# A change to a kernel

A Trainium2 kernel in raw Bass. Each change is traced through the code before it is run; then its result is given, and at the end why.

## The inputs

From the reference program:

~~~python
kernel_name = 'mk_xattn_ffn_d4_seqx_r8_3d7530'
~~~

The reference program's inputs, by name, type and shape:

~~~text
x: float32 [64, 64, 128]
ctx_1024: float32 [64, 64, 128]
L0_xattn_Wq: float32 [128, 128]
L0_xattn_bq: float32 [128]
L0_xattn_Wk: float32 [128, 128]
L0_xattn_bk: float32 [128]
L0_xattn_Wv: float32 [128, 128]
L0_xattn_bv: float32 [128]
L0_xattn_Wo: float32 [128, 128]
L0_xattn_bo: float32 [128]
L0_ffn_router_w: float32 [8, 128]
L0_ffn_expert_w1: float32 [8, 512, 128]
L0_ffn_expert_b1: float32 [8, 512]
L0_ffn_expert_w2: float32 [8, 128, 512]
L0_ffn_expert_b2: float32 [8, 128]
L1_xattn_Wq: float32 [128, 128]
L1_xattn_bq: float32 [128]
L1_xattn_Wk: float32 [128, 128]
L1_xattn_bk: float32 [128]
L1_xattn_Wv: float32 [128, 128]
L1_xattn_bv: float32 [128]
L1_xattn_Wo: float32 [128, 128]
L1_xattn_bo: float32 [128]
L1_ffn_router_w: float32 [16, 128]
L1_ffn_router_b: float32 [16]
L1_ffn_w1: float32 [16, 128, 512]
L1_ffn_b1: float32 [16, 512]
L1_ffn_w2: float32 [16, 512, 128]
L1_ffn_b2: float32 [16, 128]
L2_xattn_igate_w: float32 [8, 384]
L2_xattn_igate_b: float32 [8]
L2_xattn_fgate_w: float32 [8, 384]
L2_xattn_fgate_b: float32 [8]
L2_xattn_out_w: float32 [128]
L2_ffn_Wr: float32 [8, 128]
L2_ffn_W1: float32 [8, 128, 512]
L2_ffn_b1: float32 [8, 512]
L2_ffn_W2: float32 [8, 512, 128]
L2_ffn_b2: float32 [8, 128]
L2_ffn_fw1: float32 [128, 512]
L2_ffn_fb1: float32 [512]
L2_ffn_fw2: float32 [512, 128]
L2_ffn_fb2: float32 [128]
L3_xattn_Wq: float32 [128, 128]
L3_xattn_bq: float32 [128]
L3_xattn_Wk: float32 [128, 128]
L3_xattn_bk: float32 [128]
L3_xattn_Wv: float32 [128, 128]
L3_xattn_bv: float32 [128]
L3_xattn_Wo: float32 [128, 128]
L3_xattn_bo: float32 [128]
L3_ffn_w1: float32 [512, 128]
L3_ffn_conv_w: float32 [512, 1, 3]
L3_ffn_conv_b: float32 [512]
L3_ffn_w2: float32 [128, 512]
~~~

## The kernel

This version passes the check below. Parts that the changes do not touch are left out, as marked.

~~~python
import numpy as np
from contextlib import ExitStack
import concourse.bass as bass
from concourse import mybir
FP32 = mybir.dt.float32
BF16 = mybir.dt.bfloat16
F16 = mybir.dt.float16
I32 = mybir.dt.int32
U32 = mybir.dt.uint32
ALU = mybir.AluOpType
ACT = mybir.ActivationFunctionType
AX = mybir.AxisListType
B, S, C = 64, 64, 128
TOK = B * S
P = 128
TILES = TOK // P
GT = 4
GROUP = GT * P
NG = TILES // GT
PAIRS = GT
LN_EPS = 1e-5
# ... lines 22 to 27 stand in the diff
    def done(self, instruction):
        self.n += 1
# ... lines 30 to 32 left out
    def step(self, instruction):
        self.done(instruction)
        self.sync()
class Kit:
    def __init__(self, nc, A, ctx):
        self.nc, self.A = nc, A
        sb = lambda name, shape, dt=FP32: ctx.enter_context(nc.sbuf_tensor(name, shape, dt))
        self.X = sb("residual", [P, TILES, C])
        self.token = sb("token", [P, TILES])
        self.experts_in = ctx.enter_context(nc.semaphore("experts_in"))
# ... lines 43 to 48 stand in the diff
        self.ones = sb("ones", [P, P])
        self.not_earlier = sb("not_earlier", [P, P])
        self.iota = sb("iota", [P, P])
        self.ones16, self.not_earlier16 = sb("ones16", [P, P], F16), sb("not_earlier16", [P, P], F16)
        self.gate = sb("gate", [P, TOP_K, TILES])
        self.iota_by = sb("iota_by", [P, P, GT * TOP_K], F16)
        self.token_by = sb("token_by", [P, TILES, TOP_K], F16)
        self.slot_back = sb("slot_back", [P, TILES, TOP_K], I32)
    def passed(self, engine):
        engine.sem_inc(self.marks, 1)
def scoped(nc, stack, tag):
    sb = lambda name, shape, dt=FP32: stack.enter_context(nc.sbuf_tensor(f"{tag}_{name}", shape, dt))
    ps = lambda name, shape, dt=FP32: stack.enter_context(nc.psum_tensor(f"{tag}_{name}", shape, dt))
# ... lines 62 to 67 left out
    def sem(name):
        taken.append(nc.alloc_semaphore(name=f"{tag}_{name}"))
        return taken[-1]
# ... lines 71 to 84 left out
class Inputs:
    def __init__(self, kit, sem):
        self.kit, self.ident_in, self.loaded = kit, sem("ident_in"), sem("loaded")
        self.x_in = [sem(f"x_in{g}") for g in range(NG)]
    def load_x(self, sp, groups):
        x = self.kit.A["x"].rearrange("(t p) c -> p t c", p=P)
        for g in groups:
            sp.dma_start(self.kit.X[:, g * GT:(g + 1) * GT, :], x[:, g * GT:(g + 1) * GT, :]).then_inc(self.x_in[g], 16)
    def load_constants(self, sp):
        kit, A = self.kit, self.kit.A
# ... lines 95 to 99 left out
        kit, nc = self.kit, self.kit.nc
# ... lines 101 to 105 left out
class Fetched:
    RING = 2 * GT
    def __init__(self, kit, tag, sb, sem):
        self.kit, self.nc, self.rows_there = kit, kit.nc, MOES[tag].tiles * P
        self.rows = sb("rows", [P, self.RING, TOP_K, C])
        self.halved, self.added = sem("halved"), sem("added")
        self.here = [sem(f"here{i}") for i in range(self.RING)]
    def fetch(self, pool, f):
        slot = f % self.RING
        if f >= self.RING:
            pool.wait_ge(self.added, (f - self.RING) // 2 + 1)
# ... lines 117 to 120 left out
    def add(self, v, pair):
# ... lines 122 to 131 left out
        ins.then_inc(self.added, 1)
def mha(kit, tag, experts=None, ahead=None, ternary=None):
    nc, A = kit.nc, kit.A
    H, DH = 16, C // 16
    HH, HP, VW = H // 2, H // 2, 2 * DH + 2
# ... lines 137 to 152 stand in the diff
        O, OT = [sb(f"O{i}", [P, HP, 2, DH]) for i in range(2)], sb("OT", [C, P])
        ysb = [sb(f"ysb{i}", [P, C]) for i in range(2)]
        p_s = [ps(f"p_s{i}", [P, H * S]) for i in range(2)]
        p_j, p_t, p_o, p_y = (ps(n, [P, 512]) for n in ("p_j", "p_t", "p_o", "p_y"))
# ... lines 157 to 162 stand in the diff
            sem(n) for n in "s_ps mx_ready d_ready t_ps pT_ready o_ps rs_ready o_ready oT_ps oT_ready y_ps y_out y_added".split())
        X = kit.X
        results = Fetched(kit, experts, sb, sem) if experts else None
        inputs = None if experts else Inputs(kit, sem)
# ... lines 167 to 169 left out
        tile = lambda j: 0 <= j < TILES
        group_at = lambda n, lead: (n + lead) // GT if (n + lead) % GT == 0 and 0 <= (n + lead) // GT < NG else None
# ... lines 172 to 185 stand in the diff
        keys_there = lambda g: 16 * (H * (g // 2 + 1) - (0 if g % 2 else BY_POOL))
        @block.sync
        def _(sp):
            column = lambda n: A[f"{tag}_{n}"].rearrange("(c a) -> c a", a=1)
            if inputs:
                inputs.load_x(sp, range(1))
            def context(g):
                s = g % 2
                if g >= 2:
                    sp.wait_ge(v_ps, g - 1)
                sp.dma_start(cT[s][:, :], A["ctxT"][:, g * GROUP:(g + 1) * GROUP]).then_inc(ctx_in[s], 16)
            def keys(g):
# ... lines 198 to 228 stand in the diff
        def _(pool):
            def roots(g):
                pool.wait_ge(var_ready, g + 1)
                if g >= 1:
# ... lines 233 to 239 stand in the diff
            def add_y(j):
                pool.wait_ge(bo_added, j // GT + 1)
                pool.wait_ge(y_out, j + 1)
# ... lines 243 to 249 stand in the diff
                    nc.gpsimd.memset(Km[1][:, :, :], 0.0).then_inc(keys_blank[1], 1)
                for g in due(n, "rooted"):
                    roots(g)
                if inputs and n == -GT:
                    pool.wait_ge(kT_ready, 1)
                    pool.wait_ge(keys_blank[0], 1)
# ... lines 256 to 262 stand in the diff
                if inputs and n == 2 * GT:
                    inputs.lay_out(pool)
# ... lines 265 to 267 left out
        def _(act):
            def copy_y(j):
# ... lines 270 to 272 left out
                nc.scalar.activation(ysb[j % 2][:, :], p_y[:, P:P + C], ACT.Copy).then_inc(y_out, 1)
            def exponential(j, h):
                act.wait_ge(t_ps, 2 * j + h + 1)
                if h == 0 and j >= 1:
                    act.wait_ge(o_ps, j)
                nc.scalar.activation(PT[:, h * 512:(h + 1) * 512], p_t[:, :], ACT.Exp, scale=SCALE).then_inc(pT_ready, 1)
            def turned(j):
# ... lines 280 to 282 left out
                nc.scalar.activation(OT[:, :], p_y[:, 0:P], ACT.Identity, bias=bias["bv"][:, :]).then_inc(oT_ready, 1)
            def keys(g):
                act.wait_ge(k_ps, g + 1)
                if g >= 2:
                    act.wait_ge(keys_in[g % 2], keys_there(g - 2))
                nc.scalar.activation(KT[g % 2][:, :], p_j[:, :], ACT.Identity, bias=bias["bk"][:, :]).then_inc(kT_ready, 1)
            def values(g):
                if g == 0:
                    act.wait_ge(v_blank, 3)
                act.wait_ge(v_ps, g + 1)
                if g >= V_RING:
                    act.wait_ge(o_ps, GT * (g - V_RING) + GT)
                slots = V2[:, g % V_RING * NB:(g % V_RING + 1) * NB].rearrange("p (t e) i c -> p t e i c", e=2)
                for e in range(2):
                    for a in range(2):
                        ins = nc.scalar.activation(slots[a * S:(a + 1) * S, :, e, :, a * DH:(a + 1) * DH],
                                                   p_j[e * S:(e + 1) * S, :].rearrange("p (t i c) -> p t i c", t=GT, c=2 * DH)[:, :, :, a * DH:(a + 1) * DH], ACT.Copy)
                ins.then_inc(v_ready, 1)
            def normalised(g, half):
# ... lines 302 to 307 left out
                if half == 1:
                    ins.then_inc(xn_ready, 1)
            def rows_turned(g):
# ... lines 311 to 313 left out
                nc.scalar.activation(xnT[:, :], (p_j if g else p_t)[:, :], ACT.Copy).then_inc(xnT_ready, 1)
            def queries(g):
                act.wait_ge(q_ps, g + 1)
                if g >= 2:
                    act.wait_ge(s_ps, GT * (g - 2) + GT)
# ... lines 319 to 340 stand in the diff
                for g in due_keys(n):
                    keys(g)
                for g in due(n, "turned"):
# ... lines 344 to 350 stand in the diff
                        normalised(g, half)
        @block.vector
        def _(v):
            po = p_o[:, 0:HP * VW].rearrange("p (i c) -> p i c", c=VW)
# ... lines 355 to 364 left out
            def inverse_sums(j):
                v.wait_ge(o_ps, j + 1)
                nc.vector.reciprocal(rs[:, j % 2, :, :], po[:, :, 2 * DH:VW]).then_inc(rs_ready, 1)
            def weighted(j):
# ... lines 369 to 371 left out
                nc.vector.tensor_tensor(O[j % 2][:, :, :, :], po[:, :, 0:2 * DH].rearrange("p i (a c) -> p i a c", c=DH),
                                        rs[:, j % 2, :, :].unsqueeze(3).to_broadcast([P, HP, 2, DH]), ALU.mult).then_inc(o_ready, 1)
            def statistics(g):
                if inputs:
                    v.wait_ge(inputs.x_in[g], 16)
                else:
                    v.wait_ge(results.added, 2 * g + 2)
# ... lines 379 to 391 left out
            def shifts(g):
                v.wait_ge(rstd_ready, g + 1)
                if g >= 1:
                    v.wait_ge(xn_ready, g)
                nc.vector.scalar_tensor_tensor(shift[:, :], mv[:, :, 0], -1.0, rstd[:, :], ALU.mult, ALU.mult).then_inc(shift_ready, 1)
            def blank_keys(i):
                nc.vector.memset(Km[i][:, :, :], 0.0).then_inc(keys_blank[i], 1)
            if inputs:
# ... lines 400 to 410 stand in the diff
                    inverse_sums(n - 1)
# ... lines 412 to 417 left out
                for g in due(n, "centred"):
                    shifts(g)
                if results:
# ... lines 421 to 430 left out
        def _(pe):
            def scores(j):
                g, t = j // GT, j % GT
                if t == 0:
                    if BY_POOL and g == 0:
                        pe.wait_ge(first_keys_in, 16 * BY_POOL)
                    pe.wait_ge(keys_in[g % 2], keys_there(g))
                    pe.wait_ge(qT_ready, g + 1)
                if j >= 2:
                    pe.wait_ge(d_ready, j - 1)
                for b in range(2):
                    for r in range(2):
                        half = slice(r * S, (r + 1) * S)
                        ins = nc.tensor.matmul(p_s[j % 2][b * S:(b + 1) * S, r * 512:(r + 1) * 512], QT[g % 2][half, t * P + b * S:t * P + (b + 1) * S],
                                               Km[g % 2][half, :, (t * 2 + b) * S:(t * 2 + b + 1) * S], start=True, stop=True)
# ... lines 446 to 452 stand in the diff
                if weights and j + 1 == WEIGH_AT + weights.SUMMED:
                    weights.total(pe, p_o)
                for h in range(2):
                    pe.wait_ge(pT_ready, 2 * j + h + 1)
                    for i in range(4 * h, 4 * h + 4):
                        for b in range(2):
                            ins = nc.tensor.matmul(p_o[b * S:(b + 1) * S, i * VW:(i + 1) * VW], PT[:, i * P + b * S:i * P + (b + 1) * S],
                                                   V2[:, g % V_RING * NB + t * 2 + b, i, :], start=True, stop=True)
                ins.then_inc(o_ps, 1)
            def output(j):
                pe.wait_ge(oT_ready, j + 1)
                nc.tensor.matmul(p_y[:, P:P + C], OT[:, :], W["Wo"][:, :], start=True, stop=True).then_inc(y_ps, 1)
# ... lines 465 to 476 left out
            def keys(g):
# ... lines 478 to 480 left out
                if g >= 2:
                    pe.wait_ge(qT_ready, g)
# ... lines 483 to 489 stand in the diff
                ins.then_inc(v_ps, 1)
# ... lines 491 to 497 stand in the diff
                    ins = nc.tensor.transpose((p_j if g else p_t)[:, j * P:(j + 1) * P], xn[:, j, :], kit.ident[:, :])
                ins.then_inc(xT_ps, 1)
# ... lines 500 to 507 stand in the diff
                    weigh(n - 1)
# ... lines 509 to 512 left out
                for g in due(n, "asked"):
                    queries(g)
                if tile(n - 2):
# ... lines 516 to 522 stand in the diff
                if tile(n):
                    turn(n, 1)
class Moe:
    def __init__(self, routed, cap, fallback, gates):
        self.routed, self.cap, self.fallback, self.gates = routed, cap, fallback, gates
        self.experts = routed + fallback
        most = TOK * TOP_K // P + self.experts - 1
        self.tiles = most + most % 2
MOES = {
    "L0_ffn": Moe(8, None, 0, "probs_sum"),
# ... lines 533 to 537 left out
        sb, _, _ = scoped(kit.nc, st, tag + "_w")
        E = MOES[tag].experts
        kit.W1, kit.W2 = sb("w1", [C, E, FF]), sb("w2", [P, E, FK, C])
        kit.B1, kit.B2 = sb("b1", [P, E, FK]), sb("b2", [P, E, C])
        mix()
        moe(kit, tag)
def load_experts(kit, engine, tag, part=0, parts=1):
    A, E = kit.A, MOES[tag].experts
# ... lines 546 to 553 left out
def moe(kit, tag):
    nc = kit.nc
    with ExitStack() as st:
        sb, _, _ = scoped(nc, st, tag)
        r = Route()
        r.top = sb("top", [P, TILES, 8])
        r.values = r.top[:, :, 0:TOP_K]
        r.kept, r.weight, r.spread, r.spill = sb("kept", [P, 2, TILES]), sb("weight", [P, 2, TILES]), sb("spread", [P, TILES, MOES[tag].routed]), sb("spill", [P, TILES])
# ... lines 562 to 567 left out
        r.tile_expert = sb("tile_expert", [1, MOES[tag].tiles], I32)
        route(kit, tag, r)
# ... lines 570 to 575 stand in the diff
    E, R, T, Q = m.experts, m.routed, TILES, GT * TOP_K
    with ExitStack() as st:
        sb, ps, sem = scoped(nc, st, tag + "_r")
# ... lines 579 to 583 left out
        xn, xT = sb("xn", [P, T, C]), [sb(f"xT{i}", [C, GROUP]) for i in range(2)]
# ... lines 585 to 590 left out
        at = [pos, tot]
        sl, far, back, over = sb("sl", [P, 2, T]), sb("far", [P, 2, T]), sb("back", [P, 2, T]), sb("over", [P, T])
# ... lines 593 to 596 left out
        p_x, p_l = [ps(f"p_x{i}", [P, GROUP]) for i in range(2)], [ps(f"p_l{i}", [P, 512]) for i in range(2)]
        p_w, p_not, p_tot, p_rows = (ps(n, [P, 512]) for n in ("p_w", "p_not", "p_tot", "p_rows"))
        weights, wsum_ps, wsum_ready, halves_set, dve, var_ready, rstd_ready, shift_ready, spread, offset_ready = (
            sem(n) for n in "weights wsum_ps wsum_ready halves_set dve var_ready rstd_ready shift_ready spread offset_ready".split())
        xn_ready, xT_ps, xT_ready, logits_ps, lg_read, lg_ready, topped, kept, blank = (
            sem(n) for n in "xn_ready xT_ps xT_ready logits_ps lg_read lg_ready topped kept blank".split())
# ... lines 603 to 608 stand in the diff
        ROUNDS = 1 if not m.fallback else E
        ALL_TOPPED = 2 * NG + 1
        part = lambda q: slice(q * PART, (q + 1) * PART)
        group = lambda t, n: t[:, n * GT:(n + 1) * GT, :].rearrange("p t k -> p (t k)")
        @block.sync
# ... lines 614 to 623 stand in the diff
            nc.gpsimd.memset(half_powers[:, :], -0.5).then_inc(halves_set, 1)
            pool.wait_ge(halves_set, 1)
            for q in range(PARTS):
# ... lines 627 to 633 left out
                tt(offset[:, part(q), :], shift[:, part(q)].unsqueeze(2).to_broadcast(some), wsum[:, :].unsqueeze(1).to_broadcast(some), ALU.mult).then_inc(spread, 1)
                pool.wait_ge(spread, q + 1)
                tt(offset[:, part(q), :], offset[:, part(q), :], br[:, :].unsqueeze(1).to_broadcast(some), ALU.add).then_inc(offset_ready, 1)
            nc.gpsimd.memset(restart[:, :, 1:T], 1.0).then_inc(blank, 1)
            nc.gpsimd.memset(restart[:, :, 0:1], 0.0).then_inc(blank, 1)
            nc.gpsimd.memset(ones_e[:, :], 1.0).then_inc(blank, 1)
# ... lines 640 to 645 stand in the diff
            for k in range(TOP_K):
                tt(r.weight[:, k, :], r.values[:, :, k], top, ALU.subtract).then_inc(exps, 1)
        @block.scalar
        def _(act):
            for g in range(NG + 3):
                if g == 1:
                    act.wait_ge(wsum_ps, 1)
                    nc.scalar.activation(wsum[:, :], p_w[:, 0:R], ACT.Copy).then_inc(wsum_ready, 1)
                if g < NG:
# ... lines 655 to 657 left out
                    nc.scalar.activation(xT[g % 2][:, :], p_x[g % 2][:, :], ACT.Copy).then_inc(xT_ready, 1)
                if g >= 3:
                    act.wait_ge(shift_ready, (g - 3) * GT // PART + 1)
                    for t in range((g - 3) * GT, (g - 2) * GT):
                        ins = nc.scalar.activation(xn[:, t, :], X[:, t, :], ACT.Identity, bias=shift[:, t:t + 1], scale=rstd[:, t:t + 1])
                    ins.then_inc(xn_ready, 1)
# ... lines 664 to 669 stand in the diff
            for g in range(NG + 1):
                if g == 1:
                    pe.wait_ge(weights, 32)
                    nc.tensor.matmul(p_w[:, 0:R], kit.ones[:, :], wr[:, :], start=True, stop=True).then_inc(wsum_ps, 1)
                if g < NG:
                    if g >= 2:
                        pe.wait_ge(xT_ready, g - 1)
                    for j in range(GT):
                        ins = nc.tensor.transpose(p_x[g % 2][:, j * P:(j + 1) * P], X[:, g * GT + j, :], ident[:, :])
                    ins.then_inc(xT_ps, 1)
                if g >= 1:
                    t = (g - 1) % 2
                    pe.wait_ge(xT_ready, g)
                    if g >= 3:
                        pe.wait_ge(lg_read, g - 2)
                    for j in range(GT):
                        ins = nc.tensor.matmul(p_l[t][:, j * R:(j + 1) * R], xT[t][:, j * P:(j + 1) * P], wr[:, :], start=True, stop=True)
                    ins.then_inc(logits_ps, 1)
            for n in range(ROUNDS):
                pe.wait_ge(asked, n + 1)
                src = both[:, n, :] if m.fallback else both[:, :, :]
# ... lines 691 to 696 stand in the diff
                for q in range(Q):
                    ins = nc.tensor.matmul(p_rows[:, 0:m.tiles], at_row[n % 2][:, :, q], token_at[n % 2][:, :, q],
                                           start=(n == 0 and q == 0), stop=(n == NG - 1 and q == Q - 1))
# ... lines 700 to 703 left out
        def _(v):
# ... lines 705 to 800 left out
            slots, homes = sl, sl
            if m.fallback:
                slots = far
# ... lines 804 to 864 left out
def run_experts(kit, tag, r):
    nc, m = kit.nc, MOES[tag]
    T, D = m.tiles, 4
    with ExitStack() as st:
        sb, ps, sem = scoped(nc, st, tag + "_e")
# ... lines 870 to 872 left out
        p_x, p_h, p_y = ([ps(f"{n}{i}", [P, 512]) for i in range(2)] for n in ("p_x", "p_h", "p_y"))
        in_done, out_done = [sem(f"in_done{i}") for i in range(D)], [sem(f"out_done{i}") for i in range(D)]
        x_ps, xT_ready, w1_ready, h_ps, hb_ready, g_ready, y_ps, y_ready = (
# ... lines 876 to 980 left out
class Results:
    def __init__(self, kit, tag, sb, sem):
        self.kit, self.nc, self.rows_there = kit, kit.nc, MOES[tag].tiles * P
        self.rows, self.where = ([sb(f"{n}{i}", shape, dt) for i in range(2)] for n, shape, dt in (
            ("rows", [P, GT, TOP_K, C], FP32), ("where", [P, GT, TOP_K], I32)))
        self.staged, self.halved, self.added = sem("staged"), sem("halved"), sem("added")
        self.here = [[sem(f"here{i}{j}") for j in range(GT)] for i in range(2)]
# ... lines 988 to 1016 left out
def attention(kit, tag, experts, ahead):
    nc, A = kit.nc, kit.A
    SCALE = C ** -0.5
    NB = GROUP // S
    with ExitStack() as st:
        sb, ps, sem = scoped(nc, st, tag)
        w = {n: sb(n, [C, C]) for n in ("Wq", "Wk", "Wv", "Wo")}
        bias = {n: sb(n, [C, 1]) for n in ("bq", "bk", "bv")}
        bo = sb("bo", [P, C])
        cT = [sb(f"cT{i}", [C, GROUP]) for i in range(2)]
# ... lines 1027 to 1029 left out
        QT, KT, V = ([sb(f"{n}{i}", shape) for i in range(2)] for n, shape in (("QT", [C, GROUP]), ("KT", [C, GROUP]), ("V", [S, NB * C])))
        Pm, mx, su, rs = sb("Pm", [P, PAIRS, S]), sb("mx", [P, PAIRS]), sb("su", [P, PAIRS]), sb("rs", [P, PAIRS])
        PT, aT = sb("PT", [S, GROUP]), sb("aT", [C, GROUP])
        p_x, p_q, p_k, p_st, p_a, p_y = (ps(n, [P, 512]) for n in ("p_x", "p_q", "p_k", "p_st", "p_a", "p_y"))
        p_v = ps("p_v", [P, 1024])
        kv_in, rest_in, dve, var_ready, std_ready, rstd_ready = (sem(n) for n in ("kv_in", "rest_in", "dve", "var_ready", "std_ready", "rstd_ready"))
# ... lines 1036 to 1041 left out
        results = Results(kit, experts, sb, sem)
# ... lines 1043 to 1151 left out
                    nc.vector.scalar_tensor_tensor(aT[:, :], p_a[:, :], bias["bv"][:, :], xnT[:, group(m)], ALU.add, ALU.add).then_inc(a_ready, 1)
# ... lines 1153 to 1189 left out
                    nc.tensor.matmul(p_k[:, :], w["Wk"][:, :], cT[s][:, :], start=True, stop=True).then_inc(k_ps, 1)
# ... lines 1191 to 1194 left out
                        ins = nc.tensor.matmul(p_v[0:S, b * C:(b + 1) * C], cT[s][:, b * S:(b + 1) * S], w["Wv"][:, :], start=True, stop=True)
# ... lines 1196 to 1219 left out
                        ins = nc.tensor.matmul(p_y[:, j * C:(j + 1) * C], aT[:, j * P:(j + 1) * P], w["Wo"][:, :], start=False, stop=(j == GT - 1),
                                               skip_group_check=True)
# ... lines 1222 to 1232 left out
                    nc.tensor.matmul(p_q[:, :], w["Wq"][:, :], xnT[:, group(n + 1)], start=True, stop=True).then_inc(q_ps, 1)
            run(pe, step)
def mlstm(kit, tag, experts, ahead):
    nc, A = kit.nc, kit.A
    H, DH = 8, 16
    HH, HP = H // 2, H // 2
    VW = 2 * DH + 2
    NB = GROUP // S
    EPS = 1e-6
    FAR = 1e30
    HALVES, CHUNKS = 2, 8
    CHUNK = 2 * P
    ROWS = H * CHUNKS
# ... lines 1246 to 1248 left out
    with ExitStack() as st:
        sb, ps, sem = scoped(nc, st, tag)
# ... lines 1251 to 1256 left out
        QT, V2 = sb("QT", [C, TOK]), sb("V2", [P, B, HP, VW])
        left, en = [sb(f"left{i}", [P, GROUP]) for i in range(2)], sb("en", [P, HALVES, 2, H, CHUNKS])
        cT, c2 = [sb(f"cT{i}", [C, GROUP]) for i in range(2)], [sb(f"c2_{i}", [P, NB, C]) for i in range(2)]
# ... lines 1260 to 1264 left out
        Km, right = [sb(f"Km{i}", [C, NB, HH, S]) for i in range(2)], [sb(f"right{i}", [P, NB, HH, S]) for i in range(2)]
# ... lines 1266 to 1270 left out
        p_x, p_g, p_t, p_o = (ps(n, [P, 512]) for n in ("p_x", "p_g", "p_t", "p_o"))
        p_d, p_q = ps("p_d", [P, 1024]), ps("p_q", [P, 1024])
        spread_g = nc.dram_tensor(f"{tag}_spread_g", (HALVES, H, 2 * CHUNKS, 2, HH, S), FP32, kind="Internal").ap()
        rows_m = nc.dram_tensor(f"{tag}_rows_m", (HALVES, H, CHUNKS * CHUNK), FP32, kind="Internal").ap()
        consts_in, zeroed, blank, set_up = sem("consts_in"), sem("zeroed"), sem("blank"), sem("set_up")
        ctxT_in, ctx_in = [sem(f"ctxT_in{i}") for i in range(2)], [sem(f"ctx_in{i}") for i in range(2)]
        keys_in, right_in = [sem(f"keys_in{i}") for i in range(2)], [sem(f"right_in{i}") for i in range(2)]
        stored = sem("stored")
        dve, var_ready, std_ready, shift_ready, xn_ready, xT_ps, qT_ready, v_made, g_ps, kv_done = (
# ... lines 1280 to 1282 left out
        d_ps, s_ps, e_ready, c_ready, t_ps, cT_ready, o_ps, sums_ready, normed, cen_ready, sq_ready, hv_ready, root_ready, hr_ready, scaled, halves_set, last_scaled, y_added = (
            sem(n) for n in "d_ps s_ps e_ready c_ready t_ps cT_ready o_ps sums_ready normed cen_ready sq_ready hv_ready root_ready hr_ready scaled halves_set last_scaled y_added".split())
        X = kit.X
        results = Fetched(kit, experts, sb, sem)
# ... lines 1287 to 1292 left out
        def _(sp):
# ... lines 1294 to 1298 left out
            def context(g):
                s = g % 2
                if g >= 2:
                    sp.wait_ge(kv_done, g - 1)
                sp.dma_start(cT[s][:, :], A["ctxT"][:, g * GROUP:(g + 1) * GROUP]).then_inc(ctxT_in[s], 16)
                if g >= 2:
                    sp.wait_ge(v_made, g - 1)
                for twice in range(2):
                    sp.dma_start(c2[s][twice * S:(twice + 1) * S, :, :],
                                 A["ctx"][g * GROUP:(g + 1) * GROUP, :].rearrange("(b s) c -> s b c", s=S)).then_inc(ctx_in[s], 16)
# ... lines 1309 to 1324 left out
            def store(f):
                if f == 0:
                    sp.wait_ge(blank, 16 * HALVES)
                sp.wait_ge(chained, CHAIN * f + 3)
                for h in range(H):
                    at = f * ROWS + h * CHUNKS
                    sp.dma_start(spread_g[f, h, :, :, h % HH, :].rearrange("(c u) b t -> c (u b) t", u=2),
                                 minus_g[at:at + CHUNKS, :].rearrange("c (q t) -> c q t", t=S)).then_inc(stored, 16)
                sp.wait_ge(chained, CHAIN * f + 4)
                sp.dma_start(rows_m[f].rearrange("h (c x) -> (h c) x", x=CHUNK), minus_m[rows(f), :]).then_inc(stored, 16)
                sp.wait_ge(stored, 16 * (H + 1) * (f + 1))
# ... lines 1336 to 1374 left out
        def _(act):
# ... lines 1376 to 1430 left out
            def turned(j):
# ... lines 1432 to 1461 left out
        def _(v):
# ... lines 1463 to 1540 left out
            def normalise(k):
                f = k // CHUNKS
                at = 0
                def own(ins):
# ... lines 1545 to 1560 left out
            def spread(k):
# ... lines 1562 to 1607 left out
        def _(pe):
# ... lines 1609 to 1643 left out
            def scores(j):
# ... lines 1645 to 1650 left out
                at = lambda p, b, r: p[b * S:(b + 1) * S, r * 512:r * 512 + HH * S]
# ... lines 1652 to 1667 left out
            def values(j):
                u = j % 2
                pe.wait_ge(cT_ready, j + 1)
                if u == 0 and j >= 2:
                    if j == 2:
                        pe.wait_ge(fi_ready, 2 * HALVES)
                    if j >= 4:
                        pe.wait_ge(normed, NORM * (j // 2 - 2) + 3)
                for i in range(HP):
                    for b in range(2):
                        ins = nc.tensor.matmul(outs(j // 2)[b * S:(b + 1) * S, (u * HP + i) * VW:(u * HP + i + 1) * VW],
                                               CT[u][:, i * P + b * S:i * P + (b + 1) * S], V2[:, 2 * j + b, i, :], start=True, stop=True)
                ins.then_inc(o_ps, 1)
# ... lines 1681 to 1700 left out
class TernaryWeights:
    STEPS, SUMMED, SPLIT = 15, 3, 7
    def __init__(self, kit, tag, q, sb, sem):
        self.kit, self.tag, self.q = kit, tag, q
        self.w1, self.w2, self.taps = sb("t_w1", [C, FF]), sb("t_w2", [P, FK, C]), sb("t_taps", [P, q.TAPS, FF])
        self.wsum, self.wscale, self.wq = sb("t_wsum", [P, 2]), sb("t_wscale", [P, 2]), sb("t_wq", [P, FF])
        self.conv_b, self.part_rows = sb("t_conv_b", [P, FF]), sb("t_part_rows", [P, P])
        self.rest = [self.conv_b, sb("t_rest1", [P, FF]), sb("t_rest2", [P, FF])]
        self.part = [sb(f"t_part{i}", [P, FF], BF16) for i in range(3)]
        self.loaded, self.set_up, self.w_ps, self.mean_ready, self.split, self.placed = (sem(f"t_{n}") for n in "loaded set_up w_ps mean_ready split placed".split())
    def load(self, engine):
        A, tag = self.kit.A, self.tag
        engine.dma_start(self.w1[:, :], A[f"{tag}_w1"]).then_inc(self.loaded, 16)
        engine.dma_start(self.w2[:, :, :], A[f"{tag}_w2"]).then_inc(self.loaded, 16)
        for k in range(self.q.TAPS):
            engine.dma_start(self.taps[:, k, :], A[f"{tag}_conv_w"][k:k + 1, :].to_broadcast([P, FF])).then_inc(self.loaded, 16)
        engine.dma_start(self.conv_b[:, :], A[f"{tag}_conv_b"].rearrange("(a c) -> a c", a=1).to_broadcast([P, FF])).then_inc(self.loaded, 16)
        engine.dma_start(self.part_rows[:, :], A["part_rows"]).then_inc(self.loaded, 16)
# ... lines 1719 to 1733 left out
        elif n in (4, 8):
            m = 1 if n == 4 else 0
            ins = ts(wq[:, :], both[m], self.wscale[:, m:m + 1], q.ROUND, ALU.mult, ALU.add)
        elif n in (5, 9):
            ins = ts(wq[:, :], wq[:, :], q.ROUND, None, ALU.subtract)
        elif n in (6, 10):
# ... lines 1740 to 1774 left out
class Quantised:
    TAPS = 3
    ROUND = 1.5 * 2.0 ** 23
    def __init__(self, sb):
        self.w1t, self.w2q = sb("w1t", [C, self.TAPS, FF]), sb("w2q", [P, FK, C], BF16)
        self.wmean, self.identb = sb("wmean", [P, 2]), sb("identb", [P, P], BF16)
        self.bias_parts, self.bias_rows = sb("bias_parts", [P, FF], BF16), sb("bias_rows", [P, P], BF16)
def last_layer(kit, attn, ffn, experts, out):
    with ExitStack() as st:
        sb, _, _ = scoped(kit.nc, st, ffn)
        q = Quantised(sb)
        mha(kit, attn, experts, ternary=(ffn, q))
        quantised_ffn(kit, ffn, q, out)
def quantised_ffn(kit, tag, q, out):
    nc, A = kit.nc, kit.A
    TAPS, ROUND = q.TAPS, q.ROUND
    with ExitStack() as st:
        sb, ps, sem = scoped(nc, st, tag + "_m")
# ... lines 1793 to 1802 left out
        p_x = [ps(f"p_x{i}", [P, 512]) for i in range(2)]
# ... lines 1804 to 1806 left out
        set_up, dve, max_ready, stored = (sem(n) for n in "set_up dve max_ready stored".split())
        sums, var_ready, rstd_ready, shift_ready, xn_ready, scale_ready, rounded, xq_ready, xT_ps, xT_ready = (
            sem(n) for n in "sums var_ready rstd_ready shift_ready xn_ready scale_ready rounded xq_ready xT_ps xT_ready".split())
        h_ps, s_ready, scaled, hq_ready, hT_ps, hT_ready, y_ps, y_added = (
            sem(n) for n in "h_ps s_ready scaled hq_ready hT_ps hT_ready y_ps y_added".split())
# ... lines 1812 to 1815 left out
        def group_at(n, lead):
            return (n + lead) // GT if (n + lead) % GT == 0 and 0 <= n + lead < TILES else None
# ... lines 1818 to 1992 left out
def build(nc, A, out, phases=range(4)):
    with ExitStack() as ctx:
        kit = Kit(nc, A, ctx)
# ... lines 1996 to 2020 left out
    bias = lambda b: np.ascontiguousarray(b.reshape(-1, FK, P).transpose(2, 0, 1))
# ... lines 2022 to 2053 left out
def kernel(**inputs):
# ... lines 2055 to 2057 left out
    arrays, A = {}, {}
    for name, a in arrays_for(inputs).items():
        arrays[f"in_{name}_dram"] = a
        A[name] = nc.dram_tensor(f"in_{name}_dram", a.shape, mybir.dt.from_np(a.dtype), kind="ExternalInput").ap()
# ... lines 2062 to 2065 left out
~~~

## The check

Each version is built for the chip and then run in the instruction-level simulator with its race detector on. The run must end, and the outputs must be finite and agree with the reference within bounds. A version can fail by a data race, a semaphore race, a deadlock, NaN or inf, wrong values, a read of memory that it has not written, or a refusal by the build. The simulator fills memory that was never written with NaN and refuses most reads of bytes that still belong to an earlier tile.

## Change 1, to the kernel above

~~~diff
--- before.py
+++ after.py
@@ -22,6 +22,10 @@
 FF = 512
 FK = FF // P
 TOP_K = 2
+LAST = "L3_xattn"
+LAST_HEADS, LAST_DH = 16, C // 16
+LAST_WIDTH = 2 * LAST_DH + 2
+MADE_IN = {"L0_ffn": (0, 1), "L1_ffn": (2, 3, 4), "L2_ffn": (5, 6, 7)}
 class Chain:
     def __init__(self, engine, sem):
         self.engine, self.sem, self.n = engine, sem, 0
@@ -43,6 +47,8 @@
         self.experts_loaded = 0
         self.normed = nc.dram_tensor("normed_rows", (TOK, C), FP32, kind="Internal").ap()
         self.expert_out = nc.dram_tensor("expert_rows", (max(m.tiles for m in MOES.values()) * P, C), FP32, kind="Internal").ap()
+        self.keys_far = nc.dram_tensor("last_keys", (NG, C, GROUP), FP32, kind="Internal").ap()
+        self.values_far = nc.dram_tensor("last_values", (NG, P, GROUP // S * LAST_HEADS // 2 * LAST_WIDTH), FP32, kind="Internal").ap()
         self.marks = ctx.enter_context(nc.semaphore("marks"))
         self.minus_half = sb("minus_half", [P, GT])
         self.ident = sb("identity", [P, P])
@@ -137,16 +143,18 @@
     NB, V_RING, PARTS = GROUP // S, 3, 4
     SCALE = DH ** -0.5
     FETCH = 13
-    FIRST, LAST = -FETCH, TILES + 3
+    FIRST, END = -FETCH, TILES + 3
     with ExitStack() as st:
         sb, ps, sem = scoped(nc, st, tag)
-        W = {n: sb(n, [C, C]) for n in ("Wq", "Wk", "Wv", "Wo")}
-        bias = {n: sb(n, [C, 1]) for n in ("bq", "bk", "bv")}
+        far = tag == LAST
+        W = {n: sb(n, [C, C]) for n in ("Wq", "Wo") + (() if far else ("Wk", "Wv"))}
+        bias = {n: sb(n, [C, 1]) for n in ("bq", "bv") + (() if far else ("bk",))}
         bo = sb("bo", [P, C])
-        cT = [sb(f"cT{i}", [C, GROUP]) for i in range(2)]
+        cT = [] if far else [sb(f"cT{i}", [C, GROUP]) for i in range(2)]
+        REST = 16 * (len(W) + len(bias) + 1 - (0 if far else 2))
         stats, mv, var, rstd, shift = sb("stats", [P, GT, 6]), sb("mv", [P, GT, 2]), sb("var", [P, GT]), sb("rstd", [P, GT]), sb("shift", [P, GT])
         xn, xnT = sb("xn", [P, GT, C]), sb("xnT", [C, GROUP])
-        QT, KT = [sb(f"QT{i}", [C, GROUP]) for i in range(2)], [sb(f"KT{i}", [C, GROUP]) for i in range(2)]
+        QT, KT = [sb(f"QT{i}", [C, GROUP]) for i in range(2)], [] if far else [sb(f"KT{i}", [C, GROUP]) for i in range(2)]
         Km, V2 = [sb(f"Km{i}", [C, HH, GROUP]) for i in range(2)], sb("V2", [P, V_RING * NB, HP, VW])
         D, PT = [sb(f"D{i}", [P, H * S]) for i in range(2)], sb("PT", [P, H * S])
         mx, rs = sb("mx", [P, 2, H]), sb("rs", [P, 2, HP, 2])
@@ -157,6 +165,7 @@
         k_in, rest_in, v_blank = sem("k_in"), sem("rest_in"), sem("v_blank")
         keys_blank, first_keys_in = [sem(f"keys_blank{i}") for i in range(2)], sem("first_keys_in")
         ctx_in, keys_in = [sem(f"ctx_in{i}") for i in range(2)], [sem(f"keys_in{i}") for i in range(2)]
+        values_in = [sem(f"values_in{i}") for i in range(V_RING if far else 0)]
         dve, var_ready, rstd_ready, shift_ready, xn_ready, xT_ps, xnT_ready, q_ps, qT_ready, k_ps, kT_ready, v_ps, v_ready, bo_added = (
             sem(n) for n in "dve var_ready rstd_ready shift_ready xn_ready xT_ps xnT_ready q_ps qT_ready k_ps kT_ready v_ps v_ready bo_added".split())
         s_ps, mx_ready, d_ready, t_ps, pT_ready, o_ps, rs_ready, o_ready, oT_ps, oT_ready, y_ps, y_out, y_added = (
@@ -172,14 +181,15 @@
         def rows_at(g):
             at = GT * g
             if g == 0:
-                return dict(added=(-10, -9), spread=-8, rooted=GT - FETCH, centred=-6, scaled=(-5, -5), turned=-4, asked=-3)
+                return dict(added=(-10, -9), spread=-8, rooted=-8 if results else -9, centred=-6, scaled=(-5, -5), turned=-4, asked=-3)
             if results and g == 1:
-                return dict(added=(-2, -1), spread=-1, rooted=-2, centred=0, scaled=(0, 0), turned=at - 3, asked=at - 2)
+                return dict(added=(-2, -1), spread=-1, rooted=-4, centred=0, scaled=(0, 0), turned=at - 3, asked=at - 2)
             if results and g == 2:
                 return dict(added=(0, 1), spread=1, rooted=1, centred=2, scaled=(2, 3), turned=at - 3, asked=at - 2)
             return dict(added=(at - 10, at - 9), spread=at - 8, rooted=at - 7, centred=at - 6, scaled=(at - 6, at - 5), turned=at - 3, asked=at - 2)
         keys_at = lambda g: -2 if g == 1 else GT * g - 5
-        due_keys = lambda n: [g for g in range(NG) if keys_at(g) == n]
+        due_keys = lambda n: [g for g in range(NG) if keys_at(g) == n and not far]
+        due_values = lambda n: [g for g in range(NG) if GT * g - 4 == n and not far]
         due = lambda n, what: [g for g in range(NG) if rows_at(g)[what] == n]
         due_half = lambda n, what, i: [g for g in range(NG) if rows_at(g)[what][i] == n]
         BY_POOL = 5 if inputs else 0
@@ -198,31 +208,44 @@
                 s = g % 2
                 if g < 2:
                     sp.wait_ge(keys_blank[g], 1)
-                sp.wait_ge(kT_ready, g + 1)
+                if not far:
+                    sp.wait_ge(kT_ready, g + 1)
                 if g >= 2:
                     sp.wait_ge(s_ps, GT * (g - 2) + GT)
                 for h in range(BY_POOL if g == 0 else 0, H):
                     own = slice(h * DH, (h + 1) * DH)
-                    sp.dma_start(Km[s][own, h % HH, :], KT[s][own, :]).then_inc(keys_in[s], 16)
-            context(0)
-            sp.dma_start(W["Wk"][:, :], A[f"{tag}_Wk"]).then_inc(k_in, 16)
-            sp.dma_start(bias["bk"][:, :], column("bk")).then_inc(k_in, 16)
-            if inputs:
-                inputs.load_x(sp, range(1, 2))
-            context(1)
+                    sp.dma_start(Km[s][own, h % HH, :], kit.keys_far[g, own, :] if far else KT[s][own, :]).then_inc(keys_in[s], 16)
+            def values(g):
+                if g == 1:
+                    sp.wait_ge(xn_ready, 1)
+                if g >= V_RING:
+                    sp.wait_ge(o_ps, GT * (g - V_RING) + GT)
+                slots = V2[:, g % V_RING * NB:(g % V_RING + 1) * NB].rearrange("p b i c -> p (b i c)")
+                sp.dma_start(slots, kit.values_far[g]).then_inc(values_in[g % V_RING], 16)
+            if not far:
+                context(0)
+                sp.dma_start(W["Wk"][:, :], A[f"{tag}_Wk"]).then_inc(k_in, 16)
+                sp.dma_start(bias["bk"][:, :], column("bk")).then_inc(k_in, 16)
+                if inputs:
+                    inputs.load_x(sp, range(1, 2))
+                context(1)
             if inputs:
                 inputs.load_x(sp, range(2, 3))
             for g in range(NG):
+                if far and g >= 2:
+                    values(g)
                 keys(g)
+                if far and g < 2:
+                    values(g)
                 if inputs and g == 0:
                     inputs.load_x(sp, range(3, NG))
-                if g + 2 < NG:
+                if g + 2 < NG and not far:
                     context(g + 2)
                 if inputs and g == 1:
                     inputs.load_constants(sp)
                 if ahead and 2 <= g < 2 + PARTS:
                     load_experts(kit, sp, ahead, g - 2, PARTS)
-            sp.wait_ge(rest_in, 16 * 6)
+            sp.wait_ge(rest_in, REST)
             if weights:
                 weights.place_bias(sp)
         @block.gpsimd
@@ -233,7 +256,7 @@
                     pool.wait_ge(xn_ready, g)
                 nc.gpsimd.tensor_tensor(rstd[:, :], var[:, :], kit.minus_half[:, :], ALU.pow).then_inc(rstd_ready, 1)
             def add_bias(g):
-                pool.wait_ge(rest_in, 16 * 6)
+                pool.wait_ge(rest_in, REST)
                 pool.wait_ge(xn_ready, g + 1)
                 x = X[:, g * GT:(g + 1) * GT, :]
                 nc.gpsimd.tensor_tensor(x, x, bo[:, :].unsqueeze(1).to_broadcast([P, GT, C]), ALU.add).then_inc(bo_added, 1)
@@ -243,7 +266,7 @@
                 nc.gpsimd.tensor_tensor(X[:, j, :], X[:, j, :], ysb[j % 2][:, :], ALU.add).then_inc(y_added, 1)
             if inputs:
                 nc.gpsimd.memset(Km[0][:, :, :], 0.0).then_inc(keys_blank[0], 1)
-            for n in range(FIRST, LAST):
+            for n in range(FIRST, END):
                 if results and tile(n + FETCH):
                     results.fetch(pool, n + FETCH)
                 if inputs and n == 1 - GT:
@@ -256,7 +279,7 @@
                     for h in range(BY_POOL):
                         own = slice(h * DH, (h + 1) * DH)
                         pool.dma_start(Km[0][own, h % HH, :], KT[0][own, :]).then_inc(first_keys_in, 16)
-                if (g := group_at(n, 3)) is not None:
+                if (g := group_at(n, 1 if results else 3)) is not None:
                     add_bias(g)
                 if tile(n - 3):
                     add_y(n - 3)
@@ -319,22 +342,23 @@
                 nc.scalar.activation(QT[g % 2][:, :], (p_j if g else p_o)[:, :], ACT.Identity, bias=bias["bq"][:, :]).then_inc(qT_ready, 1)
             if inputs:
                 act.dma_start(kit.ident[:, :], A["ident"]).then_inc(inputs.ident_in, 16)
-            for n in ("Wv", "Wq", "Wo"):
+            for n in ("Wq", "Wo") if far else ("Wv", "Wq", "Wo"):
                 act.dma_start(W[n][:, :], A[f"{tag}_{n}"]).then_inc(rest_in, 16)
             for n in ("bq", "bv"):
                 act.dma_start(bias[n][:, :], A[f"{tag}_{n}"].rearrange("(c a) -> c a", a=1)).then_inc(rest_in, 16)
             act.dma_start(bo[:, :], A[f"{tag}_bo"].rearrange("(a c) -> a c", a=1).to_broadcast([P, C])).then_inc(rest_in, 16)
             if weights:
                 weights.load(act)
-            act.wait_ge(k_in, 16 * 2)
-            for n in range(FIRST, LAST):
+            if not far:
+                act.wait_ge(k_in, 16 * 2)
+            for n in range(FIRST, END):
                 if tile(n - 3):
                     copy_y(n - 3)
                 if tile(n):
                     exponential(n, 0)
                 for g in due(n, "asked"):
                     if g == 0:
-                        act.wait_ge(rest_in, 16 * 6)
+                        act.wait_ge(rest_in, REST)
                     queries(g)
                 if tile(n - 2):
                     turned(n - 2)
@@ -344,7 +368,7 @@
                     rows_turned(g)
                 if tile(n):
                     exponential(n, 1)
-                if (g := group_at(n, 4)) is not None:
+                for g in due_values(n):
                     values(g)
                 for half in range(2):
                     for g in due_half(n, "scaled", half):
@@ -400,11 +424,12 @@
                 nc.vector.memset(kit.minus_half[:, :], -0.5)
             else:
                 blank_keys(0)
-            nc.vector.memset(V2[:, :, :, :], 0.0).then_inc(v_blank, 1)
-            v.wait_ge(v_blank, 1)
-            nc.vector.memset(V2[0:S, :, :, 2 * DH:2 * DH + 1], 1.0).then_inc(v_blank, 1)
-            nc.vector.memset(V2[S:P, :, :, 2 * DH + 1:VW], 1.0).then_inc(v_blank, 1)
-            for n in range(FIRST, LAST):
+            if not far:
+                nc.vector.memset(V2[:, :, :, :], 0.0).then_inc(v_blank, 1)
+                v.wait_ge(v_blank, 1)
+                nc.vector.memset(V2[0:S, :, :, 2 * DH:2 * DH + 1], 1.0).then_inc(v_blank, 1)
+                nc.vector.memset(V2[S:P, :, :, 2 * DH + 1:VW], 1.0).then_inc(v_blank, 1)
+            for n in range(FIRST, END):
                 if tile(n + 1):
                     largest(n + 1)
                 if tile(n - 1):
@@ -446,7 +471,9 @@
                 ins.then_inc(s_ps, 1)
             def weigh(j):
                 g, t = j // GT, j % GT
-                if t == 0:
+                if t == 0 and far:
+                    pe.wait_ge(values_in[g % V_RING], 16 * (g // V_RING + 1))
+                elif t == 0:
                     pe.wait_ge(v_ready, g + 1)
                 if j >= 1:
                     pe.wait_ge(o_ready, j)
@@ -483,7 +510,7 @@
                 nc.tensor.matmul(p_j[:, :], W["Wk"][:, :], cT[g % 2][:, :], start=True, stop=True).then_inc(k_ps, 1)
             def values(g):
                 if g == 0:
-                    pe.wait_ge(rest_in, 16 * 6)
+                    pe.wait_ge(rest_in, REST)
                 pe.wait_ge(kT_ready, g + 1)
                 for t in range(GT):
                     ins = nc.tensor.matmul(p_j[:, t * C:(t + 1) * C], cT[g % 2][:, t * P:(t + 1) * P], W["Wv"][:, :], start=True, stop=True)
@@ -491,7 +518,9 @@
             def turn_rows(g):
                 if g == 0 and inputs:
                     pe.wait_ge(inputs.ident_in, 16)
-                if g >= 1:
+                if far and g >= 2:
+                    pe.wait_ge(qT_ready, g)
+                elif g >= 1 and not far:
                     pe.wait_ge(v_ready, g + 1)
                 pe.wait_ge(xn_ready, g + 1)
                 for j in range(GT):
@@ -500,8 +529,9 @@
             def queries(g):
                 pe.wait_ge(xnT_ready, g + 1)
                 nc.tensor.matmul((p_j if g else p_o)[:, :], W["Wq"][:, :], xnT[:, :], start=True, stop=True).then_inc(q_ps, 1)
-            pe.wait_ge(k_in, 16 * 2)
-            for n in range(FIRST, LAST):
+            if not far:
+                pe.wait_ge(k_in, 16 * 2)
+            for n in range(FIRST, END):
                 if tile(n + 1):
                     scores(n + 1)
                 if tile(n - 1):
@@ -516,7 +546,7 @@
                     turn_back(n - 2)
                 for g in due_keys(n):
                     keys(g)
-                if (g := group_at(n, 4)) is not None:
+                for g in due_values(n):
                     values(g)
                 for g in due(n, "turned"):
                     turn_rows(g)
@@ -570,6 +600,76 @@
         run_experts(kit, tag, r)
 class Route:
     pass
+class LastKeys:
+    def __init__(self, kit, tag, sb, sem, banks_k, banks_v):
+        self.kit, self.nc, self.groups = kit, kit.nc, MADE_IN[tag]
+        self.p_k, self.p_v = banks_k, banks_v
+        self.Wk, self.Wv, self.bk = sb("Wk", [C, C]), sb("Wv", [C, C]), sb("bk", [C, 1])
+        self.cT = [sb(f"cT{i}", [C, GROUP]) for i in range(len(self.groups))]
+        self.KT = [sb(f"KT{i}", [C, GROUP]) for i in range(2)]
+        self.V2 = [sb(f"V2_{i}", [P, GROUP // S, LAST_HEADS // 2, LAST_WIDTH]) for i in range(2)]
+        self.kv_in, self.v_blank, self.k_ps, self.v_ps, self.k_made, self.v_made = (
+            sem(n) for n in "kv_in v_blank k_ps v_ps k_made v_made".split())
+        self.k_out, self.v_out = ([sem(f"{n}{i}") for i in range(2)] for n in ("k_out", "v_out"))
+    def load(self, sp):
+        A = self.kit.A
+        sp.dma_start(self.Wk[:, :], A[f"{LAST}_Wk"]).then_inc(self.kv_in, 16)
+        sp.dma_start(self.Wv[:, :], A[f"{LAST}_Wv"]).then_inc(self.kv_in, 16)
+        sp.dma_start(self.bk[:, :], A[f"{LAST}_bk"].rearrange("(c a) -> c a", a=1)).then_inc(self.kv_in, 16)
+        for i, g in enumerate(self.groups):
+            sp.dma_start(self.cT[i][:, :], A["ctxT"][:, g * GROUP:(g + 1) * GROUP]).then_inc(self.kv_in, 16)
+    def blank(self, pool):
+        memset, done = self.nc.gpsimd.memset, self.v_blank
+        for V2 in self.V2:
+            memset(V2[:, :, :, :], 0.0).then_inc(done, 1)
+        pool.wait_ge(done, 2)
+        for V2 in self.V2:
+            memset(V2[0:S, :, :, 2 * LAST_DH:2 * LAST_DH + 1], 1.0).then_inc(done, 1)
+        pool.wait_ge(done, 4)
+        for V2 in self.V2:
+            memset(V2[S:P, :, :, 2 * LAST_DH + 1:LAST_WIDTH], 1.0).then_inc(done, 1)
+        pool.wait_ge(done, 6)
+    def products(self, pe, i):
+        nc = self.nc
+        if i == 0:
+            pe.wait_ge(self.kv_in, 16 * (3 + len(self.groups)))
+        if i >= 2:
+            pe.wait_ge(self.k_made, i - 1)
+        nc.tensor.matmul(self.p_k[i % 2][:, :], self.Wk[:, :], self.cT[i][:, :], start=True, stop=True).then_inc(self.k_ps, 1)
+        if i >= 2:
+            pe.wait_ge(self.v_made, i - 1)
+        for t in range(GT):
+            ins = nc.tensor.matmul(self.p_v[i % 2][:, t * C:(t + 1) * C], self.cT[i][:, t * P:(t + 1) * P], self.Wv[:, :], start=True, stop=True)
+        ins.then_inc(self.v_ps, 1)
+    def copies(self, act, i):
+        nc, b = self.nc, i % 2
+        act.wait_ge(self.k_ps, i + 1)
+        if i >= 2:
+            act.wait_ge(self.k_out[b], 16 * (i // 2))
+        nc.scalar.activation(self.KT[b][:, :], self.p_k[b][:, :], ACT.Identity, bias=self.bk[:, :]).then_inc(self.k_made, 1)
+        if i == 0:
+            act.wait_ge(self.v_blank, 6)
+        act.wait_ge(self.v_ps, i + 1)
+        if i >= 2:
+            act.wait_ge(self.v_out[b], 16 * (i // 2))
+        slots = self.V2[b][:, :, :, :].rearrange("p (t e) i c -> p t e i c", e=2)
+        for e in range(2):
+            for a in range(2):
+                one = slice(a * LAST_DH, (a + 1) * LAST_DH)
+                ins = nc.scalar.activation(slots[a * S:(a + 1) * S, :, e, :, one],
+                                           self.p_v[b][e * S:(e + 1) * S, :].rearrange("p (t i c) -> p t i c", t=GT, c=2 * LAST_DH)[:, :, :, one], ACT.Copy)
+        ins.then_inc(self.v_made, 1)
+    def store(self, sp, i):
+        b, g = i % 2, self.groups[i]
+        sp.wait_ge(self.k_made, i + 1)
+        sp.dma_start(self.kit.keys_far[g], self.KT[b][:, :]).then_inc(self.k_out[b], 16)
+        sp.wait_ge(self.v_made, i + 1)
+        sp.dma_start(self.kit.values_far[g], self.V2[b][:, :, :, :].rearrange("p b i c -> p (b i c)")).then_inc(self.v_out[b], 16)
+    def stored(self, sp):
+        for b in range(2):
+            count = len(range(b, len(self.groups), 2))
+            sp.wait_ge(self.k_out[b], 16 * count)
+            sp.wait_ge(self.v_out[b], 16 * count)
 NOWHERE = 1 << 20
 def route(kit, tag, r):
     nc, A, m = kit.nc, kit.A, MOES[tag]
@@ -603,6 +703,8 @@
         asked, totalled, counted, exps, rows_ready, matched, tokens_ready, summed, listed, te_ready, te_ps = (
             sem(n) for n in "asked totalled counted exps rows_ready matched tokens_ready summed listed te_ready te_ps".split())
         X = kit.X
+        last_keys = LastKeys(kit, tag, sb, sem, p_x, p_l)
+        made = range(len(last_keys.groups))
         block = st.enter_context(nc.Block())
         PART = 2 * GT
         PARTS = T // PART
@@ -614,10 +716,14 @@
         def _(sp):
             sp.dma_start(wr[:, :], A[f"{tag}_router_w"]).then_inc(weights, 16)
             sp.dma_start(br[:, :], A[f"{tag}_router_b"].rearrange("(a c) -> a c", a=1).to_broadcast([P, R])).then_inc(weights, 16)
+            last_keys.load(sp)
             for g in range(NG):
                 sp.wait_ge(xn_ready, g + 1)
                 sp.dma_start(kit.normed[g * GROUP:(g + 1) * GROUP, :].rearrange("(t p) c -> p t c", p=P), xn[:, g * GT:(g + 1) * GT, :]).then_inc(kept, 16)
+            for i in made:
+                last_keys.store(sp, i)
             sp.wait_ge(kept, 16 * NG)
+            last_keys.stored(sp)
         @block.gpsimd
         def _(pool):
             tt = nc.gpsimd.tensor_tensor
@@ -640,6 +746,7 @@
             nc.gpsimd.memset(r.open[:, :], 1.0).then_inc(blank, 1)
             for k in range(TOP_K):
                 nc.gpsimd.memset(M[k][:, R - 1 + m.fallback:E, :], 0.0).then_inc(blank, 1)
+            last_keys.blank(pool)
             top = r.values[:, :, 0]
             pool.wait_ge(topped, ALL_TOPPED)
             tt(r.spread[:, :, :], r.logits[:, :, :], top.unsqueeze(2).to_broadcast([P, T, R]), ALU.subtract).then_inc(exps, 1)
@@ -664,6 +771,8 @@
             act.wait_ge(exps, 3)
             nc.scalar.activation(r.spread[:, :, :], r.spread[:, :, :], ACT.Exp)
             nc.scalar.activation(r.weight[:, :, :], r.weight[:, :, :], ACT.Exp).then_inc(exps, 1)
+            for i in made:
+                last_keys.copies(act, i)
             act.wait_ge(exps, 4)
         @block.tensor
         def _(pe):
@@ -691,6 +800,10 @@
                 width = T if m.fallback else E * T
                 nc.tensor.matmul(p_tot[:, 0:width], kit.ones16[:, :], src, start=True, stop=True).then_inc(totalled, 1)
                 nc.tensor.matmul(p_not[:, 0:width], kit.not_earlier16[:, :], src, start=True, stop=True).then_inc(counted, 1)
+            pe.wait_ge(xT_ready, NG)
+            pe.wait_ge(lg_read, NG)
+            for i in made:
+                last_keys.products(pe, i)
             for n in range(NG):
                 pe.wait_ge(rows_ready, n + 1)
                 pe.wait_ge(tokens_ready, n + 1)
~~~

### Trace

1. Hunks, in order.
- Globals LAST, LAST_HEADS=16, LAST_DH=8, LAST_WIDTH=18, if `C // 16` is taken at C=128.
- Kit gains DRAM `keys_far` and `values_far`.
- `mha`: `far`, smaller W and bias, no cT or KT in far, `REST`, `values_in[3]`, `LAST` renamed `END`.
- `rows_at`: `rooted` moves for groups 0 and 1 with results.
- SP: keys from `keys_far`, new `values(g)`.
- Pool: `REST`, and `add_bias` lead 3 becomes 1 with results.
- ACT: shorter loads, `due_values`.
- Vector: V2 blanks only if not far.
- PE: `weigh` waits on `values_in`, `turn_rows` has new waits, and `values` and `keys` do not run in far.
- New `LastKeys`, called from `route` on SP, Pool, ACT and PE, on banks p_x and p_l.

2. Shapes. DH = 128//16 = 8, HP = 8, VW = 18, NB = 512//64 = 8. One V2 slot holds 8·8·18 = 1152 floats. `values_far` has `8*16//2*18` = 1152 per partition, and `V2_{i}` is [128, 8, 8, 18], so all agree. `keys_far[g, own, :]` is [8, 512], as is `Km[s][own, h % HH, :]`. MADE_IN covers groups 0..7, and NG = 32//4 = 8.

3. PSUM in `products`: can p_x or p_l still be in use? `pe.wait_ge(xT_ready, NG)` needs all 8 ACT copies out of p_x. `pe.wait_ge(lg_read, NG)` needs 8 reads of p_l; the loop's own `lg_read, g - 2` shows one increment per group. Group i=2 returns to bank 0 after `k_made >= 1` and `v_made >= 1`. Those two waits guard the reuse.

4. Staging buffers with three groups. `copies(2)` waits for `k_out[0] >= 16` and `v_out[0] >= 16`, full counts of `store(0)`. `stored` waits for 32 on b=0 and 16 on b=1. With two groups it is 16 and 16. The DRAM rows have landed before that block ends.

5. Can `route` deadlock? PE at i=2 needs `k_made` 1, from ACT after `exps` 3. Those come from Pool after `blank` (v_blank 2, 4, 6, its own memsets) and `topped` 17. Vector's topping lines are left out, but it needs logits, which PE issued before. The asked rounds also precede `products`. No printed edge leads back to the later `rows_ready` loop. ACT increments `exps` to 4 before `copies`.

6. V blanks: column 2·8=16 is 1.0 on partitions 0..63 and column 17 on 64..127, as in the old Vector memsets. ACT waits `v_blank` 6 before its first write into V2, and writes only columns 0..15.

7. SBUF in `route`: W 1 KiB, cT at most 6 KiB, KT 4 KiB, V2 2·4608 = 9 KiB, about 20 KiB more. The other buffers are partly left out, so a total cannot be formed. The printed ones (X 16 KiB, experts at most about 72 KiB, xn 16 KiB) leave wide room under about 208 KiB.

8. `REST`. Not far: 4+3+1−2 = 6, giving 96, the old count. Far: 2+2+1 = 5, giving 80, matching Wq, Wo, bq, bv, bo on ACT.

9. SP order in far: keys(0), values(0), keys(1), values(1) after `xn_ready` 1, values(2), keys(2) after s_ps 4, values(3) after o_ps 4, keys(3) after s_ps 8. For g=4: values(4) needs o_ps 8, from weigh(7) at n=8. PE meets scores(9) there, group 2, whose keys are already sent. keys(4) needs s_ps 12. scores(12) needs keys(3), sent before. At g=7, values(7) needs o_ps 20 (n=20), and scores(21) uses group 5, already sent. No cycle. Each `values_in` slot receives its next 16 only after `o_ps` of the group that waited on it, so its counts are separate.

10. Pool moves. `roots(1)` at n=-4 waits for `var_ready` 2, which Vector makes at n=-1. Fetches issued by then run to f=9. Vector needs tiles 4..7 for that, so Pool does not starve it. `add_bias(1)` at n=3 needs `xn_ready` 2 from ACT n=0. `add_y(4)` at n=7 needs bo_added 2. Consistent.

11. p_j and p_t in far: turn_rows(0) writes p_t and queries(0) writes p_o. turn_rows(1) is the first use of p_j, so no wait is needed. turn_rows(2) waits for `qT_ready` 2, after ACT read queries(1) from p_j. Covered.

12. Waits that left with the removed PE work. In far PE no longer runs `values(g)`, which held `if g == 0: pe.wait_ge(rest_in, REST)`. It ran at n=-4, before `queries(0)` at n=-3. It also loses `k_in` and `kT_ready`, which guard only Wk, bk and cT. What did `rest_in` guard besides Wv? PE's `queries(g)` reads `W["Wq"]`.

13. Does another edge order the Wq load before that read? `queries(0)` waits only on `xnT_ready` 1. ACT makes that in `rows_turned(0)` at n=-4. ACT's own `act.wait_ge(rest_in, REST)` stands under "asked", at n=-3, so after that increment. Issuing the DMA on ACT earlier is no completion: the Trainium skill, on DMA, makes the full completion semaphore the only order for the landed data. `turn_rows(0)` waits on `xn_ready` 1, fed by Vector statistics, Pool `roots(0)` at -8 and ACT scaling at -5. Pool waits for `rest_in` only in `add_bias`, first at n=-1. SP waits for it only after its whole loop.

14. Could an omitted line hold such a wait? A wait with the old 96 would never be met by 80, and the hunks rewrite four sites: SP, Pool, ACT and PE `values`. `queries` on PE is printed whole. Some omitted lines of `rows_turned` and `normalised` are unseen, but ACT waiting afresh at "asked" fits with none there.

15. Wo and bv: `output` follows `oT_ready`, after ACT waited for REST, so ordered. bq is read by ACT after its wait. Only Wq on PE is bare.

16. Weighing. The new stores, banks and slot counts close. The one open pair is the DMA into `W["Wq"]` against PE's `queries(0)` matmul in L3_xattn. The load is issued at the layer's start while the first statistics wait on fetched rows, so the bytes have probably landed and no NaN would be read. The pair is unordered on every schedule, and the race detector should report it. Correction to step 1: with C=128 and 16 heads, DH is 8 as used, so no sum changes.

Verdict before the run: it fails with a data race (chance of passing: 7 in 100).

### Result

The version failed with a data race.

~~~text
RaceCondition: Single-core race (core 0)
READ(L3_xattn_Wq) without proper synchronization with prior op WRITE(L3_xattn_Wq) that updates L3_xattn_rest_in to 16, but this READ only waited on L3_xattn_rest_in >= 0 since its last clear or decrement (1099 increments before that are not counted). The prior op is SDMA packets on HWDGE queue of Activation (qActDynamicHW) engines 0,1,2,3,4,5,6,7,8,9,10,11,12,13,14,15 (#21 on engine 0).
Prior Instruction I-16089 : ACT DMACopy out=[dt.float32@L3_xattn_Wq_set:[[128, 128], [1, 128]]] in=[dt.float32@in_L3_xattn_Wq_dram_set:[[128, 128], [1, 128]]] queue=qActDynamicHW mode=Copy oob_is_err=True cce_op=AluOpType.bypass single_packet=False ant_dge_precooked=True  update:S[L3_xattn_rest_in]+=16
Current Instruction I-17148 :  PE Matmult wait:S[L3_xattn_xnT_ready]>=1 out=[dt.float32@L3_xattn_p_o_set:[[512, 128], [1, 512]]] in=[dt.float32@L3_xattn_xnT_set:[[512, 128], [1, 512]], dt.float32@L3_xattn_Wq_set:[[128, 128], [1, 128]]] start_tensor_calc=True stop_tensor_calc=True tile_size=(128, 128) tile_position=(0, 0)  update:S[L3_xattn_q_ps]++1
~~~

## Trying a fix

Steps 12 and 13 found this fault. The READ is the PE matmul that waits only for `L3_xattn_xnT_ready` 1; the WRITE is the Activation-queue load of `L3_xattn_Wq`, whose semaphore PE waited on only to 0. PE's first `queries` needs `rest_in` at `REST`, 80 here.

~~~diff
--- before.py
+++ after.py
@@ -529,4 +529,6 @@
             def queries(g):
                 pe.wait_ge(xnT_ready, g + 1)
+                if far and g == 0:
+                    pe.wait_ge(rest_in, REST)
                 nc.tensor.matmul((p_j if g else p_o)[:, :], W["Wq"][:, :], xnT[:, :], start=True, stop=True).then_inc(q_ps, 1)
             if not far:
~~~

Five loads on ACT each add 16, so `REST` is 80 and PE reads `Wq` only after all have landed. The loads are issued before ACT's loop and depend on nothing from PE, so the wait closes no cycle. Later groups follow in PE's order, and `Wo` is covered too. The remaining risk is a second fault in the new far path, among left-out lines, that this race hid; the traced counts make that unlikely. Chance of passing: 88 in 100.

The patched version passed the check.

The run confirms that the wait removes the race on `Wq` and that no second fault shows in the simulator; the patched version was not run on a chip. The patch cures the fault and keeps the whole change. The count is shared by the five loads, so PE's first query product now also waits for `Wo`, `bq`, `bv` and `bo`. No other printed place needs the same wait. The new `rooted` and `add_bias` rows were not tested alone.

## Why change 1 failed

The rule is the Trainium skill's on DMA: landed data is shown only by the full completion count.

Before the change, PE's `values(0)` at n=-4 waited for all six loads, one step ahead of `queries(0)` at n=-3, so a wait written for Wv covered Wq too.

On a chip the same order is missing. A late load would give the matmul stale weights, although the early issue makes that unlikely (not run).

The trace in hindsight. The forecast was right, and by the true cause. Step 12 decided it by listing the waits that left with PE's `values(g)`, and step 13 by finding no other edge to the load. One clause of step 12 is false: `kT_ready` did not guard only Wk, bk and cT. In PE's `values(g)` it also kept the matmuls from overwriting `p_j` before ACT had copied the keys out of it. With `far` the keys and values no longer use `p_j`, so nothing follows from the slip.

Steps 3 and 5 rest partly on left-out lines (the `lg_read` increments, the topping on Vector), step 7 on a partial sum, and step 10 on unseen Vector lines. Step 14 argued around omitted lines in `rows_turned` and `normalised`; the message settles that doubt, since it shows PE with no counted wait on the load's semaphore. Step 16's "probably landed" is a guess that no run shows. The pass of the patched version agrees with what the trace found on keys, values, banks and the moved Pool work, in the simulator.

To carry over. When a change skips a block of engine work in one mode, list every semaphore wait inside it and, for each, all buffers its count covered; a later access on that engine, or on one that waits for it, may have had no other order. Here that was the read of Wq behind the Wv wait.
